# A change to a kernel

A Trainium2 kernel in raw Bass. Each change is traced through the code before it is run; then its result is given, and at the end why.

## The inputs

From the reference program:

~~~python
kernel_name = 'mk_seq_preln_d1_jaxref_r8_a8c573'
_drawn_inputs = setup_inputs
def setup_inputs(seed: int=0):
    np.random.seed(seed)
    _w = jnp.asarray
    def _L0_attn_setup():
        import jax, jax.numpy as jnp
        import numpy as np
        B, T, E, H = (2, 256, 128, 16)
        D = E // H
        key = jax.random.key(seed)
        k = jax.random.split(key, 6)
        return {'x': jax.random.normal(k[0], (B, T, E), dtype=jnp.float32), 'w_att_val': jax.random.normal(k[1], (H, D, D), dtype=jnp.float32) * (6.0 / D) ** 0.5, 'wv_w': jax.random.normal(k[2], (E, E), dtype=jnp.float32) * E ** (-0.5), 'wv_b': jnp.zeros((E,), dtype=jnp.float32), 'out_w': jax.random.normal(k[3], (E, E), dtype=jnp.float32) * E ** (-0.5), 'out_b': jnp.zeros((E,), dtype=jnp.float32)}
    _L0_attn_in = _L0_attn_setup()
    def _L0_ffn_setup():
        import jax, jax.numpy as jnp
        import numpy as np
        B, T, C, E, K, CAP, H = (8, 256, 128, 8, 2, 512, 512)
        key = jax.random.key(seed)
        ks = jax.random.split(key, 6)
        s = 0.02
        return {'x': jax.random.normal(ks[0], (B, T, C), jnp.float32), 'rw1': s * jax.random.normal(ks[1], (C, H), jnp.float32), 'rb1': jnp.zeros((H,), jnp.float32), 'rw2': s * jax.random.normal(ks[2], (H, E), jnp.float32), 'rb2': jnp.zeros((E,), jnp.float32), 'ew1': s * jax.random.normal(ks[3], (E, C, H), jnp.float32), 'eb1': jnp.zeros((E, H), jnp.float32), 'ew2': s * jax.random.normal(ks[4], (E, H, C), jnp.float32), 'eb2': jnp.zeros((E, C), jnp.float32)}
    _L0_ffn_in = _L0_ffn_setup()
    _d = {'L0_attn_x': _L0_attn_in['x'], 'L0_attn_w_att_val': _L0_attn_in['w_att_val'], 'L0_attn_wv_w': _L0_attn_in['wv_w'], 'L0_attn_wv_b': _L0_attn_in['wv_b'], 'L0_attn_out_w': _L0_attn_in['out_w'], 'L0_attn_out_b': _L0_attn_in['out_b'], 'L0_ffn_rw1': _L0_ffn_in['rw1'], 'L0_ffn_rb1': _L0_ffn_in['rb1'], 'L0_ffn_rw2': _L0_ffn_in['rw2'], 'L0_ffn_rb2': _L0_ffn_in['rb2'], 'L0_ffn_ew1': _L0_ffn_in['ew1'], 'L0_ffn_eb1': _L0_ffn_in['eb1'], 'L0_ffn_ew2': _L0_ffn_in['ew2'], 'L0_ffn_eb2': _L0_ffn_in['eb2']}
    _x0 = _d['L0_attn_x']
    _d['L0_attn_x'] = jax.random.normal(jax.random.fold_in(jax.random.key(seed), 1), (8, 512, 128), dtype=_x0.dtype)
    del _x0
    return _d
def setup_inputs(seed=0):
    import zlib
    import numpy as np
    out = dict(_drawn_inputs(seed))
    spreads = {'L0_attn_wv_b': (0.0, 0.1),
     'L0_attn_out_b': (0.0, 0.1),
     'L0_ffn_rb1': (0.0, 0.1),
     'L0_ffn_rb2': (0.0, 0.1),
     'L0_ffn_eb1': (0.0, 0.757),
     'L0_ffn_eb2': (0.0, 0.1)}
    factors = {'L0_ffn_ew1': 2.693}
    for name, (base, spread) in spreads.items():
        noise = np.random.default_rng([zlib.crc32(name.encode()), seed]).standard_normal(out[name].shape)
        drawn = base * np.exp(spread * noise) if base else spread * noise
        out[name] = jnp.asarray(drawn.astype(out[name].dtype))
    for name, factor in factors.items():
        out[name] = (out[name] * factor).astype(out[name].dtype)
    return out
~~~

## The kernel

This version passes the check below. Parts that the changes do not touch are left out, as marked.

~~~python
from contextlib import ExitStack
import concourse.bass as bass
from concourse import mybir
F32 = mybir.dt.float32
BF16 = mybir.dt.bfloat16
I32 = mybir.dt.int32
U32 = mybir.dt.uint32
ALU = mybir.AluOpType
ACT = mybir.ActivationFunctionType
AXIS = mybir.AxisListType
P = 128
NB, T, C = 8, 512, 128
NH, D = 16, 8
TT = T // P
# ... lines 15 to 20 left out
NE, CAP, HID = 8, 512, 512
HC = HID // P
NTOK = NB * T
REC = C + 2
RECS = 3
SCALE = float(D) ** -0.5
EPS = 1e-5
DROPPED = float(1 << 20)
SLOTS = 8
UNITS = HG * TT
# ... lines 31 to 58 stand in the diff
    for at_g, at_j, name, reader, ahead, part in SMALL:
        if (at_g, at_j) == (g, j):
            i = G - 1 if name == "avT" else b + ahead
# ... lines 62 to 68 stand in the diff
    return (G + 1, j + PAIRS - 2) if j < 2 else (G + 2, j - 2)
FIRST, LAST = -2 * GB, NG + 2 * GB
def turns():
    act, dve = {}, {}
    for G in range(FIRST, LAST):
        for j in range(SLOTS):
            if live(G, NG):
                for i in range(2):
                    act["exp", G, 2 * j + i] = len(act)
            X, u = plain_of(G, j)
            if live(X, NG):
                for i in range(2):
                    dve["plain", X, 2 * u + i] = len(dve)
            for name, reader, i, part in small_uses(G, j):
                mine = act if reader == "act" else dve
                mine[name, i, part] = len(mine)
    return act, dve
ACT_TURN, DVE_TURN = turns()
def act_turn(name, i, part=0):
    return ACT_TURN[name, i, part] + 1 if i >= 0 else 0
def dve_turn(name, i, part=0):
    return DVE_TURN[name, i, part] + 1 if i >= 0 else 0
def half(i):
    return i // 2
def build(nc, x, w_att, wv_w, wv_b, out_w, out_b, rw1, rb1, rw2, rb2, ew1, eb1, ew2, eb2, out):
# ... lines 94 to 99 left out
    with ExitStack() as ctx:
        def sb(name, shape, dt=F32):
            return ctx.enter_context(nc.sbuf_tensor(name, shape, dt))
        def sem(name):
            return ctx.enter_context(nc.semaphore(name))
        ident = sb("ident", [P, P])
        identb = sb("identb", [P, P], BF16)
        before = sb("before", [P, P], BF16)
# ... lines 108 to 124 left out
        slot_end = sb("slot_end", [P, 1, NE])
        x_all = sb("x_all", [P, NB, TT, C])
        x_bo = sb("x_bo", [P, TT, C])
# ... lines 128 to 131 left out
        zT = sb("zT", [P, T])
# ... lines 133 to 146 left out
        oT = sb("oT", [P, T])
        x2_all = sb("x2_all", [P, NB, TT, C])
# ... lines 149 to 151 left out
        rec = [sb(f"rec{i}", [P, TT, 2, REC]) for i in range(RECS)]
        yT = sb("yT", [P, T])
        hid = sb("hid", [P, HC, T])
        logT = sb("logT", [P, T])
        logits = sb("logits", [P, TT, NE])
        tmp = sb("tmp", [P, TT, NE])
        top = sb("top", [P, 2, TT, 1])
        pick = sb("pick", [P, 2, TT, 1])
        chosen = sb("chosen", [P, 2, TT, NE])
        mask = sb("mask", [P, TT, NE], BF16)
        gap = sb("gap", [P, TT])
# ... lines 163 to 168 stand in the diff
        slot_e = sb("slot_e", [P, 2, TT, NE])
        slot_f = sb("slot_f", [P, 2, TT, 1])
        slot = [sb(f"slot{i}", [P, 2, TT, 1], I32) for i in range(RECS)]
        token = sb("token", [P, 1, TT])
        later = sb("later", [P, 2, TT])
        blank = sb("blank", [P, 1, TT, REC])
        rec_l = [sb(f"rec_l{i}", [P, TT, REC]) for i in range(2)]
# ... lines 176 to 187 left out
        def act_bank(name, i, part=0):
            return ps[:, ACT_TURN[name, i, part] % ACT_BANKS, :]
        def dve_bank(name, i, part=0):
            return ps[:, BANK_ACC + 1 + DVE_TURN[name, i, part] % DVE_BANKS, :]
        att_in, raw_in, loaded, small_in = sem("att_in"), sem("raw_in"), sem("loaded"), sem("small_in")
        bias_in = sem("bias_in")
        x0_in, x_rest_in = sem("x0_in"), sem("x_rest_in")
        rec_blank, y_blank = sem("rec_blank"), sem("y_blank")
        rec_out = [sem(f"rec_out{i}") for i in range(RECS)]
        pool_c, dve_c, act_c, pe_c = sem("pool_c"), sem("dve_c"), sem("act_c"), sem("pe_c")
        act_full, act_read = sem("act_full"), sem("act_read")
        dve_full, dve_read = sem("dve_full"), sem("dve_read")
        av_part, av_out = sem("av_part"), sem("av_out")
        kT_in = [sem(f"kT_in{i}") for i in range(4)]
        qT_in = [sem(f"qT_in{i}") for i in range(2)]
        mT_in = [sem(f"mT_in{i}") for i in range(2)]
        split_k_done, split_done, m_done = sem("split_k_done"), sem("split_done"), sem("m_done")
        stat_a_done, z_done = sem("stat_a_done"), sem("z_done")
        xbo_done, stat_b_done, y_norm = sem("xbo_done"), sem("stat_b_done"), sem("y_norm")
        gap_done, egap_done, mask_done, route_done = (sem("gap_done"), sem("egap_done"), sem("mask_done"),
                                                      sem("route_done"))
        setup_q, split_q, max_q, ln_q, ln2_q, dest_q = (sem("setup_q"), sem("split_q"), sem("max_q"),
# ... lines 210 to 215 stand in the diff
        xT_full, xT_done = sem("xT_full"), sem("xT_done")
        h_full, h_act, h_dve = sem("h_full"), sem("h_act"), sem("h_dve")
        y_tile, y_full, y_bias, y_done, meta_done = sem("y_tile"), sem("y_full"), sem("y_bias"), sem("y_done"), sem("meta_done")
        f_in, done_out = [[sem(f"f_in{k}{c}") for c in range(NB)] for k in range(2)], sem("done_out")
        f_sum, f_done = sem("f_sum"), sem("f_done")
        def landed(sems, X):
            n = len(sems)
# ... lines 223 to 225 left out
        def _(sp):
# ... lines 227 to 234 left out
            def weights_2(e, r):
                sp.dma_start(w2[r][:, :, :], ew2[e].rearrange("(c p) n -> p c n", p=P)).then_inc(w2_in[r], 16)
                sp.dma_start(b2[r][:, :, :], eb2[bass.ds(e, 1), :].rearrange("(a b) c -> a b c", a=1)
                             .broadcast_to([P, 1, C])).then_inc(w2_in[r], 16)
            def stacked(dst):
                return dst[:, :, :].rearrange("p a (t c) -> p (a t) c", c=P)
            def flat(src):
                return src[:, :, :, :, :].rearrange("p a t i c -> p (a t i c)")
            def keys(X):
                sp.wait_ge(split_k_done, X + 1)
                need(sp, act_full, act_turn("exp", X - 4, UNITS - 1))
                sp.dma_start_transpose(stacked(ks[X % 4]), flat(ka[X % 2])).then_inc(kT_in[X % 4], 16)
            def queries(X):
                sp.wait_ge(split_done, X + 1)
                need(sp, dve_full, dve_turn("plain", X - 2, UNITS - 1))
                sp.dma_start_transpose(stacked(qs[X % 2]), flat(qa[X % 4])).then_inc(qT_in[X % 2], 16)
            def queries_less_maxima(X):
                sp.wait_ge(m_done, X + 1)
                need(sp, act_full, act_turn("exp", X - 2, UNITS - 1))
                sp.dma_start_transpose(stacked(qm[X % 2]), flat(qa[X % 4])).then_inc(mT_in[X % 2], 16)
            def blanks(n):
                if n < NE // 2:
                    sp.dma_start(rec_d.rearrange("(p e n) r -> p e n r", p=P, n=TT)[:, 2 * n:2 * n + 2, :, :],
                                 blank[:, :, :, :].broadcast_to([P, 2, TT, REC])).then_inc(rec_blank, 16)
# ... lines 259 to 261 left out
            for G in range(FIRST, LAST):
                if live(G + 3, NG):
                    keys(G + 3)
                    queries(G + 3)
                if live(G + 1, NG):
# ... lines 267 to 270 left out
                if live(G, NE // 2 + NB):
                    blanks(G)
                if live(G - NE // 2 - NB, 2):
# ... lines 274 to 276 left out
            def rows(e, r):
# ... lines 278 to 280 left out
            def expert(e, r):
                rows(e, r)
# ... lines 283 to 286 left out
            for i in range(RECS):
                sp.wait_ge(rec_out[i], 16 * 2 * TT * ((NB - 1 - i) // RECS + 1))
            rows(0, 0)
            rows(1, 1)
# ... lines 291 to 299 left out
        def _(pe):
# ... lines 301 to 316 left out
            def score(G, j, i):
# ... lines 318 to 320 left out
                need(pe, act_read, act_turn("exp", G, 2 * j + i) - ACT_BANKS)
                head = slice(STACK * i, STACK * i + STACK)
                pe.matmul(act_bank("exp", G, 2 * j + i), ks[G % 4][head, pair, st * P:(st + 1) * P],
                          qm[G % 2][head, pair, :], start=True, stop=True).then_inc(act_full, 1)
            def plain(X, u, i):
# ... lines 326 to 329 left out
                need(pe, dve_read, dve_turn("plain", X, 2 * u + i) - DVE_BANKS)
                head = slice(STACK * i, STACK * i + STACK)
                pe.matmul(dve_bank("plain", X, 2 * u + i), qs[X % 2][head, pair, tt * P:(tt + 1) * P],
                          ks[X % 4][head, pair, :], start=True, stop=True).then_inc(dve_full, 1)
            def values(G, st):
                if st == 0:
                    need(pe, av_out, G)
                    pe.wait_ge(act_read, act_turn("qv", G // GB, 1))
                pe.wait_ge(act_read, act_turn("exp", G, HG * st + HG - 1))
# ... lines 339 to 346 left out
            def small(name, reader, i, part):
                if reader == "act":
                    need(pe, act_read, act_turn(name, i, part) - ACT_BANKS)
# ... lines 350 to 356 left out
                elif name == "oT":
                    pe.wait_ge(dve_read, dve_turn("avT", GB * i + GB - 1))
# ... lines 359 to 363 left out
                elif name == "yT":
                    for tt in range(TT):
                        pe.wait_ge(y_norm, TT * i + tt + 1)
                        mm = pe.transpose(bank[:, tt * P:(tt + 1) * P], rec[i % RECS][:, tt, 0, 0:C], ident[:, :])
                elif name == "qv":
                    pe.wait_ge(act_read, act_turn("zT", i))
                    for n in range(2):
                        tt = 2 * part + n
                        mm = pe.matmul(bank[:, n * 2 * C:(n + 1) * 2 * C], zT[:, tt * P:(tt + 1) * P],
                                       w_qv[:, :, :].rearrange("p a c -> p (a c)"), start=True, stop=True)
                elif name == "out":
                    pe.wait_ge(act_read, act_turn("oT", i))
                    for tt in range(TT):
                        mm = pe.matmul(bank[:, tt * C:(tt + 1) * C], oT[:, tt * P:(tt + 1) * P], w_out[:, :],
                                       start=True, stop=True)
                elif name == "hid":
                    pe.wait_ge(loaded, 16 * 3)
                    pe.wait_ge(act_read, act_turn("yT", i))
                    mm = pe.matmul(bank, rw1_s[:, part * P:(part + 1) * P], yT[:, :], start=True, stop=True)
                elif name == "logT":
                    pe.wait_ge(act_read, act_turn("hid", i, HC - 1))
                    for c in range(HC):
                        mm = pe.matmul(bank[32 * c:32 * c + 32, :], rw2_s[:, c, :], hid[:, c, :],
                                       start=True, stop=True)
                elif name == "logit":
                    pe.wait_ge(act_read, act_turn("logT", i))
                    for tt in range(TT):
                        mm = pe.matmul(bank[:, tt * NE:(tt + 1) * NE], logT[:, tt * P:(tt + 1) * P],
                                       picker[:, :], start=True, stop=True)
                elif name == "rank":
                    pe.wait_ge(mask_done, i + 1)
                    for tt in range(TT):
                        pe.matmul(bank[:, 0:TT * NE], before[:, :],
                                  mask[:, tt:tt + 1, :].broadcast_to([P, TT, NE]), start=(tt == 0), stop=False)
                    for tt in range(TT - 1):
                        pe.matmul(bank[:, (tt + 1) * NE:TT * NE], identb[:, :],
                                  mask[:, tt:tt + 1, :].broadcast_to([P, TT - 1 - tt, NE]),
# ... lines 401 to 404 left out
                mm.then_inc(act_full if reader == "act" else dve_full, 1)
            for G in range(FIRST, LAST):
                for j in range(SLOTS):
# ... lines 408 to 412 left out
                    for i in range(2):
                        if live(G, NG):
                            score(G, j, i)
                        if live(X, NG):
                            plain(X, u, i)
                    if j == 1 and live(G - 1, NG):
                        values(G - 1, TT - 1)
                    elif j % 2 and j > 1 and live(G, NG):
# ... lines 421 to 451 left out
            def expert(e, r, last=False):
                first(e, r, (0, 1))
                second(e - 1, 1 - r)
                if not last:
                    rows_T(e + 1, 1 - r)
                first(e, r, (2, 3))
            pe.wait_ge(act_read, len(ACT_TURN))
            pe.wait_ge(dve_read, len(DVE_TURN))
# ... lines 460 to 467 left out
            expert(NE - 1, 1, last=True)
            second(NE - 1, 1)
        @block.scalar
        def _(act):
            act.dma_start(bv_col[:, :], wv_b.rearrange("(c a) -> c a", a=1)).then_inc(small_in, 16)
            act.dma_start(bo_raw[:, :], out_b.rearrange("(a c) -> a c", a=1).broadcast_to([P, C]))\
               .then_inc(small_in, 16)
            act.dma_start(rw1_s[:, :], rw1).then_inc(loaded, 16)
            act.dma_start(rb2_row[:, :], rb2.rearrange("(a c) -> a c", a=1).broadcast_to([P, NE]))\
# ... lines 477 to 485 left out
            def exps(G, j):
                st, pair = j // 2, j % 2
                need(act, av_part, TT * (G - 1) + st + 1)
                for i in range(2):
                    act.wait_ge(act_full, act_turn("exp", G, 2 * j + i))
                    act.activation(probs[:, st, 2 * pair + i, :], act_bank("exp", G, 2 * j + i),
                                   ACT.Exp, scale=SCALE).then_inc(act_read, 1)
            def read_out(name, i, part):
                src = act_bank(name, i, part)
# ... lines 495 to 501 stand in the diff
                elif name == "yT":
                    dst = yT[:, :]
                    need(act, act_full, act_turn("hid", i - 1, HC - 1))
                elif name == "qv":
                    tiles = slice(2 * part, 2 * part + 2)
                    both = src.rearrange("p (t a c) -> p t a c", t=2, a=2)
                    need(act, split_done, GB * (i - 1))
                    act.wait_ge(act_full, act_turn(name, i, part))
                    act.activation(q[i % 2][:, tiles, :], both[:, :, 0, :], ACT.Copy)
                    need(act, av_part, TT * GB * (i - 2))
                    dst = va[i % 3][:, tiles, :, 0:D]
                    src = both[:, :, 1, :].rearrange("p t (h d) -> p t h d", d=D)
# ... lines 514 to 519 stand in the diff
                act.wait_ge(act_full, act_turn(name, i, part))
                act.activation(dst, src, func, bias=bias).then_inc(act_read, 1)
            for G in range(FIRST, LAST):
                for j in range(SLOTS):
                    if (G, j) == (-5, 5):
                        raw_weights()
                    if (G, j) == (-3, 6):
                        raw_biases()
                    if live(G, NG):
                        exps(G, j)
                    if j == 1 and live(G - 1, NG):
                        act.wait_ge(av_part, TT * G)
                        need(act, dve_full, dve_turn("avT", G - 2))
                        act.activation(av[:, :], acc, ACT.Copy).then_inc(av_out, 1)
                    for name, reader, i, part in small_uses(G, j):
                        if reader == "act":
                            read_out(name, i, part)
                    at = E_GAP_APART if G // GB == NB else E_GAP
                    if (G % GB, j) == at and live(G // GB - 2, NB):
                        act.wait_ge(gap_done, G // GB - 1)
                        act.activation(e_gap[:, :], gap[:, :], ACT.Exp).then_inc(egap_done, 1)
# ... lines 541 to 554 left out
        def _(v):
# ... lines 556 to 561 left out
            def statistics(src, stat, tiles, q):
                for tt in tiles:
                    v.bn_stats(stat[:, tt, :], src[:, tt, :]).then_inc(q, 1)
# ... lines 565 to 575 left out
            for tt in range(TT):
                v.tensor_scalar(z[0][:, tt, :], x_all[:, 0, tt, :], mv_a[:, 0, tt, 0:1], ln_a[:, 1, 0, tt:tt + 1],
                                ALU.subtract, ALU.mult).then_inc(z_done, 1)
# ... lines 579 to 588 left out
            v.tensor_tensor(bo_row[:, :], acc[:, 0:C], bo_raw[:, :], ALU.add).then_inc(dve_c, 1)
            def read_heads(G):
                b, g = G // GB, G % GB
                t4 = dve_bank("avT", G).rearrange("p (t h c) -> p t h c", t=TT, h=HG)
                need(v, dve_read, dve_turn("avT", G - 1))
                v.wait_ge(dve_full, dve_turn("avT", G))
                v.reciprocal(inv_sum[:, :, :, :], t4[:, :, :, D:D + 1]).then_inc(inv_q, 1)
                v.wait_ge(inv_q, G + 1)
                if g == 0:
                    need(v, act_full, act_turn("oT", b - 1))
                v.tensor_tensor(o_tok[:, :, HG * g:HG * g + HG, :], t4[:, :, :, 0:D],
                                inv_sum[:, :, :, :].broadcast_to([P, TT, HG, D]), ALU.mult).then_inc(dve_read, 1)
            def read_out(b):
                v.wait_ge(xbo_done, b + 1)
                v.wait_ge(dve_full, dve_turn("out", b))
                v.tensor_tensor(x2_all[:, b, :, :].rearrange("p t c -> p (t c)"), dve_bank("out", b),
                                x_bo[:, :, :].rearrange("p t c -> p (t c)"), ALU.add).then_inc(dve_read, 1)
            def normalise_last(k):
                r = rec[k % RECS]
                v.wait_ge(rec_out[k % RECS], 16 * 2 * TT * (k // RECS))
                v.wait_ge(stat_b_done, k + 1)
                v.wait_ge(ln2_q, 3 * k + 2)
                for tt in range(TT):
# ... lines 612 to 620 stand in the diff
                    ins.then_inc(route_q, 1)
                def last():
                    v.wait_ge(route_q, n)
                def largest(k):
                    step(v.tensor_reduce(top[:, k, :, :], logits[:, :, :], AXIS.X, ALU.max))
                def at_largest(k):
                    step(v.tensor_tensor(tmp[:, :, :], logits[:, :, :], top[:, k, :, :].broadcast_to([P, TT, NE]),
                                         ALU.is_equal))
                def numbered(k):
                    step(v.tensor_tensor(tmp[:, :, :], tmp[:, :, :], falling[:, :, :].broadcast_to([P, TT, NE]),
                                         ALU.mult))
                def first_place(k):
                    step(v.tensor_reduce(pick[:, k, :, :], tmp[:, :, :], AXIS.X, ALU.max))
                def one_hot(k):
                    step(v.tensor_tensor(chosen[:, k, :, :], falling[:, :, :].broadcast_to([P, TT, NE]),
                                         pick[:, k, :, :].broadcast_to([P, TT, NE]), ALU.is_equal))
                if h == 1:
                    v.wait_ge(pool_c, 4)
                    v.wait_ge(loaded, 16 * 3)
                    v.wait_ge(dve_full, dve_turn("logit", i))
                    need(v, egap_done, i)
                    v.tensor_tensor(logits[:, :, :],
                                    dve_bank("logit", i)[:, 0:TT * NE].rearrange("p (t e) -> p t e", t=TT),
                                    rb2_row[:, :].rearrange("p (a e) -> p a e", a=1).broadcast_to([P, TT, NE]),
                                    ALU.add).then_inc(dve_read, 1)
                elif h == 2:
                    v.wait_ge(dve_read, dve_turn("logit", i))
                    largest(0)
                elif h in (3, 9):
                    last()
                    if h == 9:
                        v.tensor_tensor(gap[:, :], top[:, 1, :, 0], top[:, 0, :, 0], ALU.subtract)\
                         .then_inc(gap_done, 1)
                    at_largest(h // 9)
                elif h in (4, 10):
                    last()
                    numbered(h // 10)
                elif h in (5, 11):
                    last()
                    need(v, dest_q, 4 * (i - 1) + 1 if i > 0 else 0)
# ... lines 661 to 666 stand in the diff
                    step(v.scalar_tensor_tensor(out=logits[:, :, :], in0=chosen[:, 0, :, :], scalar=-3.0e38,
                                                in1=logits[:, :, :], op0=ALU.mult, op1=ALU.add))
                elif h == 8:
                    last()
# ... lines 671 to 677 stand in the diff
                    v.wait_ge(egap_done, i + 1)
# ... lines 679 to 687 stand in the diff
                    v.wait_ge(dve_full, dve_turn("rank", i))
                    ranks = dve_bank("rank", i)
                    step(v.tensor_tensor(pos[:, :, :], ranks[:, 0:TT * NE].rearrange("p (t e) -> p t e", t=TT),
                                         taken[:, :, :].broadcast_to([P, TT, NE]), ALU.add))
                    last()
                    v.tensor_tensor(taken[:, 0, :], ranks[:, TT * NE:(TT + 1) * NE], taken[:, 0, :], ALU.add)\
                     .then_inc(dve_read, 1)
                elif h == 17:
                    last()
                    step(v.tensor_tensor(over[:, :, :], pos[:, :, :], slot_end[:, :, :].broadcast_to([P, TT, NE]),
                                         ALU.is_ge))
                elif h == 18:
                    last()
                    step(v.scalar_tensor_tensor(out=addr[:, :, :, :].rearrange("p a t e -> p (a t) e"),
                                                in0=over[:, :, :], scalar=DROPPED, in1=pos[:, :, :],
                                                op0=ALU.mult, op1=ALU.add))
                elif h == 19:
                    last()
                    step(v.tensor_tensor(slot_e[:, :, :, :], chosen[:, :, :, :],
                                         addr[:, :, :, :].broadcast_to([P, 2, TT, NE]), ALU.mult))
                elif h == 20:
                    last()
                    step(v.tensor_reduce(slot_f[:, :, :, :], slot_e[:, :, :, :], AXIS.X, ALU.add))
                elif h == 21:
                    last()
                    v.tensor_copy(slot[i % RECS][:, :, :, :], slot_f[:, :, :, :]).then_inc(route_done, 1)
            def maximum(X, u):
                pair, tt = u // TT, u % TT
                if u == 0:
                    need(v, m_done, X - 1)
                for i in range(2):
                    v.wait_ge(dve_full, dve_turn("plain", X, 2 * u + i))
                    v.tensor_reduce(neg_max[X % 2][:, pair, tt, i, :], dve_bank("plain", X, 2 * u + i), AXIS.X,
                                    ALU.max, negate=True).then_inc(dve_read, 1)
            def side_work(G, j):
# ... lines 723 to 728 stand in the diff
                        read_out(n)
                    elif name == "logit":
                        route(n, 1)
                    elif name == "rank":
# ... lines 733 to 744 stand in the diff
                            normalise_last(k)
                if live(i, NB):
                    for h in (ROUTE_APART if i == NB - 2 else ROUTE).get((g, j), ()):
                        route(i, h)
            for G in range(FIRST, LAST):
                for j in range(SLOTS):
                    X, u = plain_of(G, j)
                    if live(X, NG):
                        maximum(X, u)
                    side_work(G, j)
            def routing_of(e, r):
                v.wait_ge(rl_in[r], 16 * (half(e) + 1))
                need(v, y_out[r], 16 * TT * half(e))
                v.tensor_copy(meta[r][:, :, :].bitcast(I32), rec_l[r][:, :, C:C + 2].bitcast(I32))\
                 .then_inc(meta_done, 1)
            def expert(e, r):
                routing_of(e, r)
                need(v, y_full, 2 * (e - 1))
                for c in range(2, HC):
                    v.wait_ge(h_full, HC * e + c + 1)
                    v.tensor_scalar(hT[r][:, c, :], ps[:, 2 + c, :], b_hid[:, bass.ds(HC * e + c, 1)], 0.0,
                                    ALU.add, ALU.max).then_inc(h_dve, 1)
            def weigh(e, r):
                need(v, y_out[r], 16 * TT * half(e))
                v.wait_ge(meta_done, e + 1)
                for h in range(2):
                    tiles = slice(2 * h, 2 * h + 2)
                    v.wait_ge(y_full, 2 * e + h + 1)
                    v.tensor_tensor(yb[r][:, tiles, :], ps[:, 6 + h, 0:2 * C].rearrange("p (t c) -> p t c", t=2),
                                    b2[r][:, :, :].broadcast_to([P, 2, C]), ALU.add).then_inc(y_bias, 1)
                    v.wait_ge(y_bias, 2 * e + h + 1)
                    for n in range(2 * h, 2 * h + 2):
                        v.tensor_tensor(y[r][:, n, :], yb[r][:, n, :],
                                        meta[r][:, n, 0:1].broadcast_to([P, C]), ALU.mult).then_inc(y_done, 1)
            def weigh_last(e, r):
                need(v, y_out[r], 16 * TT * half(e))
                v.wait_ge(meta_done, e + 1)
                for n in range(TT):
                    v.wait_ge(y_tile, n + 1)
                    v.tensor_tensor(yb[r][:, n, :], ps[:, 2 + n, 0:C], b2[r][:, 0, :], ALU.add).then_inc(y_bias, 1)
                    v.wait_ge(y_bias, 2 * e + n + 1)
                    v.tensor_tensor(y[r][:, n, :], yb[r][:, n, :],
                                    meta[r][:, n, 0:1].broadcast_to([P, C]), ALU.mult).then_inc(y_done, 1)
# ... lines 788 to 794 left out
            for c in range(NB):
                v.wait_ge(f_in[0][c], 16)
                v.tensor_tensor(f_y[c][:, 0, :, :], x2_all[:, c, :, :], f_y[c][:, 0, :, :], ALU.add).then_inc(f_sum, 1)
            for c in range(NB):
                v.wait_ge(f_in[1][c], 16)
                v.wait_ge(f_sum, c + 1)
                v.tensor_tensor(f_y[c][:, 1, :, :], f_y[c][:, 0, :, :], f_y[c][:, 1, :, :], ALU.add).then_inc(f_done, 1)
        @block.gpsimd
        def _(pool):
# ... lines 804 to 814 left out
            pool.tensor_scalar(ln_a[:, 0, 0, :], mv_a[:, 0, :, 1], 1.0, EPS, ALU.mult, ALU.add).then_inc(ln0_q, 1)
# ... lines 816 to 819 left out
            finished(pool.tensor_copy(blocks, w_small[:, :].rearrange("p (a e) -> p a e", a=1)
                                      .broadcast_to([P, NH, D])))
            finished(pool.affine_select(out=blocks, in_=blocks, compare_op=ALU.is_ge, fill=0.0, base=0,
                                     pattern=[[-D, NH], [0, D]], channel_multiplier=1))
            pool.affine_select(out=blocks, in_=blocks, compare_op=ALU.is_ge, fill=0.0, base=D - 1,
# ... lines 825 to 827 left out
            def router_constants():
# ... lines 829 to 840 left out
                pool.iota(taken[:, 0, :], pattern=[[CAP, NE]], base=0, channel_multiplier=0,
                          allow_small_or_imprecise_dtypes=True)
                pool.iota(slot_end[:, 0, :], pattern=[[CAP, NE]], base=CAP, channel_multiplier=0,
# ... lines 844 to 849 left out
                pool.tensor_copy(bv_all[:, :], bv_col[:, :].broadcast_to([P, P])).then_inc(pool_c, 1)
            def split(X, n, whole, dst, places_1, places_2, place_3, ready):
                steps_before = 6 * X + 3 * n
                parts = dst[:, :, :, :, 0:MROW].rearrange("p a t i (s d) -> p (a t i) s d", d=D)
# ... lines 854 to 858 left out
                def repeated(tile, times):
                    return by_head(tile).rearrange("p n (s d) -> p n s d", s=1)                        .broadcast_to([P, TT * HG, times, D])
                part_2 = parts[:, :, places_2, :]
                pool.tensor_scalar(by_pair(part_1), whole, 1.0, 0.0, ALU.mult, ALU.add).then_inc(split_q, 1)
                pool.wait_ge(split_q, steps_before + 1)
                pool.tensor_scalar(parts[:, :, places_1, :], repeated(part_1, 3), 1.0, 0.0, ALU.mult, ALU.add)
                pool.tensor_tensor(by_pair(left), whole, by_pair(part_1), ALU.subtract).then_inc(split_q, 1)
                pool.wait_ge(split_q, steps_before + 2)
                pool.tensor_scalar(part_2, repeated(left, 2), 1.0, 0.0, ALU.mult, ALU.add).then_inc(split_q, 1)
                pool.wait_ge(split_q, steps_before + 3)
                pool.tensor_tensor(parts[:, :, place_3, :], by_head(left), part_2[:, :, 0, :], ALU.subtract)                    .then_inc(ready, 1)
# ... lines 870 to 876 left out
            def split_queries(X):
# ... lines 878 to 881 left out
                pool.wait_ge(act_read, act_turn("qv", b, 1))
                whole = q[b % 2][:, :, :].rearrange("p t (a c) -> p a t c", c=2 * D)[:, 2 * i:2 * i + 2, :, :]
                split(X, 1, whole, qa[X % 4], slice(0, 5, 2), slice(1, 4, 2), 5, split_done)
            def maxima(X):
                m, into = neg_max[X % 2], qa[X % 4]
                pool.wait_ge(*landed(qT_in, X))
                pool.wait_ge(dve_read, dve_turn("plain", X, UNITS - 1))
                pool.tensor_scalar(into[:, :, :, :, MROW:MROW + 1], m[:, :, :, :, :], 1.0, 0.0, ALU.mult, ALU.add)                    .then_inc(max_q, 1)
                pool.wait_ge(max_q, X + 1)
                pool.tensor_tensor(into[:, :, :, :, MROW + 1:MROW + 2], m[:, :, :, :, :],
                                   into[:, :, :, :, MROW:MROW + 1], ALU.subtract).then_inc(m_done, 1)
            def scales(mv, ln, halves, sem_q, i):
                pool.tensor_scalar(ln(0), mv(1), 1.0, EPS, ALU.mult, ALU.add).then_inc(sem_q, 1)
                pool.tensor_scalar(ln(2), mv(0), -1.0, 0.0, ALU.mult, ALU.add).then_inc(sem_q, 1)
# ... lines 896 to 902 left out
            def normalise_in(b):
                need(pool, split_k_done, GB * (b - 1))
                need(pool, act_full, act_turn("zT", b - 2))
                for tt in range(TT):
                    pool.tensor_scalar(z[b % 2][:, tt, :], x_all[:, b, tt, :], ln_a[:, 2, b, tt:tt + 1],
                                       ln_a[:, 1, b, tt:tt + 1], ALU.add, ALU.mult).then_inc(z_done, 1)
            def normalise_sum(k):
                r = rec[k % RECS]
                pool.wait_ge(stat_b_done, k + 1)
                need(pool, rec_out[k % RECS], 16 * 2 * TT * (k // RECS))
                need(pool, act_full, act_turn("yT", k - 2))
                if k == NB - 1:
                    pool.tensor_scalar(ln_b[:, 0, :], mv_b[:, :, 1], 1.0, EPS, ALU.mult, ALU.add).then_inc(ln2_q, 1)
# ... lines 916 to 919 left out
                for tt in range(TT if k < NB - 1 else 0):
                    pool.tensor_scalar(r[:, tt, :, 0:C], x2_all[:, k, tt:tt + 1, :].broadcast_to([P, 2, C]),
                                       ln_b[:, 2, tt:tt + 1], ln_b[:, 1, tt:tt + 1], ALU.add, ALU.mult)                        .then_inc(y_norm, 1)
            def destinations(k):
                pool.wait_ge(mask_done, k + 1)
                pool.tensor_tensor(later[:, 0, :], pick[:, 0, :, 0], pick[:, 1, :, 0], ALU.subtract)
                pool.tensor_tensor(later[:, 1, :], pick[:, 1, :, 0], pick[:, 0, :, 0], ALU.subtract)\
                    .then_inc(dest_q, 1)
                pool.wait_ge(dest_q, 4 * k + 1)
                pool.tensor_scalar(later[:, :, :], later[:, :, :], 0.0, float(NTOK), ALU.is_lt, ALU.mult)\
                    .then_inc(dest_q, 1)
                pool.wait_ge(dest_q, 4 * k + 2)
                pool.tensor_tensor(later[:, :, :], later[:, :, :], token[:, :, :].broadcast_to([P, 2, TT]), ALU.add)\
                    .then_inc(dest_q, 1)
                pool.wait_ge(dest_q, 4 * k + 3)
                pool.tensor_scalar(rec[k % RECS][:, :, :, C + 1].rearrange("p t c -> p c t").bitcast(I32),
                                   later[:, :, :], 1.0, 0.0, ALU.mult, ALU.add)
# ... lines 937 to 942 stand in the diff
                for n in rows:
                    tt, c = n // 2, n % 2
                    pool.indirect_dma_start(
                        out=rec_d, out_offset=bass.IndirectOffsetOnAxis(
# ... lines 947 to 954 stand in the diff
            for G in range(FIRST, LAST):
                b, g = G // GB, G % GB
                if live(G + 3, NG):
                    split_keys(G + 3)
                    if G == -3:
                        router_constants()
# ... lines 961 to 966 stand in the diff
                    scales_in(slice(1, NB), 0)
                if g == (2 if b < 0 else 0) and live(b + 1, NB - 1):
                    normalise_in(b + 2)
                if g == 3 and live(b, NB):
# ... lines 971 to 980 stand in the diff
                    pool.wait_ge(y_done, TT * e + n + 1)
                    pool.indirect_dma_start(
                        out=y_d, out_offset=bass.IndirectOffsetOnAxis(
                            ap=meta[r][:, n, 1:2].bitcast(U32), axis=0),
                        in_=y[r][:, n, :], in_offset=None, bounds_check=2 * NTOK - 1,
                        oob_is_err=False).then_inc(y_out[r], 16)
            pool.wait_ge(y_blank, 16 * 2 * NB)
# ... lines 988 to 1011 left out
~~~

## The check

Each version is built for the chip and then run in the instruction-level simulator with its race detector on. The run must end, and the outputs must be finite and agree with the reference within bounds. A version can fail by a data race, a semaphore race, a deadlock, NaN or inf, wrong values, a read of memory that it has not written, or a refusal by the build. The simulator fills memory that was never written with NaN and refuses most reads of bytes that still belong to an earlier tile.

## Change 1, to the kernel above

~~~diff
--- before.py
+++ after.py
@@ -31,28 +31,32 @@
 PAIRS = HG * TT // 2
 ACT_BANKS, BANK_ACC, DVE_BANKS = 4, 4, 3
 SMALL = [
-    (0, 0, "qv", "act", 1, 1), (0, 2, "logit", "dve", -2, 0), (0, 4, "avT", "dve", 0, 0), (0, 6, "oT", "act", -1, 0),
-    (1, 0, "out", "dve", -1, 0), (1, 2, "zT", "act", 2, 0), (1, 4, "avT", "dve", 0, 0), (1, 6, "qv", "act", 2, 0),
-    (2, 0, "yT", "act", -1, 0), (2, 2, "hid", "act", -1, 0), (2, 4, "avT", "dve", 0, 0), (2, 6, "hid", "act", -1, 1),
-    (3, 0, "hid", "act", -1, 2), (3, 2, "hid", "act", -1, 3), (3, 4, "avT", "dve", 0, 0), (3, 4, "rank", "dve", -2, 0),
-    (3, 6, "logT", "act", -1, 0),
+    (0, 0, "qv", "act", 1, 1), (0, 2, "logT", "act", -2, 0), (0, 4, "avT", "dve", 0, 0), (0, 6, "oT", "act", -1, 0),
+    (1, 0, "out", "act", -1, 0), (1, 2, "logit", "dve", -2, 0), (1, 4, "avT", "dve", 0, 0), (1, 6, "zT", "act", 2, 0),
+    (2, 0, "qv", "act", 2, 0), (2, 2, "yT", "act", -1, 0), (2, 4, "avT", "dve", 0, 0), (2, 6, "hid", "act", -1, 0),
+    (3, 0, "hid", "act", -1, 1), (3, 2, "hid", "act", -1, 2), (3, 4, "avT", "dve", 0, 0), (3, 4, "rank", "act", -2, 0),
+    (3, 6, "hid", "act", -1, 3),
 ]
 SMALL_APART = [
-    (1, 6, "rank", "dve", -2, 0), (3, 4, "zT", "act", 2, 0), (3, 6, "qv", "act", 2, 0),
+    (0, 4, "logit", "dve", -2, 0), (1, 0, "out", "dve", -1, 0),
+    (1, 6, "rank", "dve", -2, 0), (3, 4, "rank", "dve", -2, 0), (3, 4, "zT", "act", 2, 0), (3, 6, "qv", "act", 2, 0),
 ]
-ROUTE = {(0, 3): (2, 3), (0, 5): (4, 5), (0, 6): (6,), (0, 7): (7,),
-         (2, 0): (8,), (2, 1): (9,), (2, 2): (10,), (2, 3): (11,), (2, 5): (12,), (2, 6): (13,),
-         (3, 0): (14,), (3, 1): (15,), (3, 5): (17, 18), (3, 6): (19, 20), (3, 7): (21,)}
-ROUTE_APART = {(0, 3): (2, 3), (0, 5): (4, 5, 6, 7), (0, 6): (8, 9, 10), (0, 7): (11, 12, 13),
+ROUTE = {(1, 3): (2, 3), (1, 6): (4,), (1, 7): (5,),
+         (2, 0): (6,), (2, 1): (7,), (2, 2): (8,), (2, 3): (9,), (2, 6): (10,), (2, 7): (11,),
+         (3, 0): (12,), (3, 1): (13,), (3, 2): (14,), (3, 3): (15,), (3, 6): (16,),
+         (3, 7): (17, 18, 19, 20, 21)}
+ROUTE_APART = {(0, 5): (2, 3, 4, 5), (0, 6): (6, 7, 8), (0, 7): (9, 10, 11), (1, 3): (12, 13),
                (1, 5): (14, 15), (1, 7): (17, 18, 19, 20, 21)}
-E_GAP, E_GAP_APART = (2, 4), (1, 1)
+E_GAP, E_GAP_APART = (2, 5), (1, 1)
 def live(i, n):
     return 0 <= i < n
 def need(eng, sem, count):
     if count > 0:
         eng.wait_ge(sem, count)
 def apart(name, i, part):
-    return (name, i) == ("rank", NB - 2) or name in ("zT", "qv") and part == 0 and i in (0, 1)
+    if (name, i) in (("logit", NB - 2), ("out", NB - 1)):
+        return True
+    return name == "rank" and i in (NB - 2, NB - 1) or name in ("zT", "qv") and part == 0 and i in (0, 1)
 def small_uses(G, j):
     b, g = G // GB, G % GB
     uses = []
@@ -62,7 +66,8 @@
             if live(i, NG if name == "avT" else NB) and not apart(name, i, part):
                 uses.append((name, reader, i, part))
     for at_g, at_j, name, reader, ahead, part in SMALL_APART:
-        if (at_g, at_j) == (g, j) and apart(name, b + ahead, part):
+        last_but_one = (name, at_g) == ("rank", 1)
+        if (at_g, at_j) == (g, j) and apart(name, b + ahead, part) and (name != "rank" or last_but_one == (b == NB)):
             uses.append((name, reader, b + ahead, part))
     return uses
 def plain_of(G, j):
@@ -163,6 +168,8 @@
         e_gap = sb("e_gap", [P, TT])
         den = sb("den", [P, TT])
         taken = sb("taken", [P, 1, NE])
+        ranks_s = sb("ranks_s", [P, (TT + 1) * NE])
+        half_e = sb("half_e", [P, 2, TT, NE // 2])
         pos = sb("pos", [P, TT, NE])
         over = sb("over", [P, TT, NE])
         addr = sb("addr", [P, 1, TT, NE])
@@ -210,6 +217,7 @@
                                                         sem("ln_q"), sem("ln2_q"), sem("dest_q"))
         ln0_q, half_set = sem("ln0_q"), sem("half_set")
         st_q, st2_q, inv_q, route_q = sem("st_q"), sem("st2_q"), sem("inv_q"), sem("route_q")
+        x2_done, gates_done, places_q = sem("x2_done"), sem("gates_done"), sem("places_q")
         def two(name):
             return [sem(f"{name}{r}") for r in range(2)]
         w1_in, w2_in, rl_in, y_out = two("w1_in"), two("w2_in"), two("rl_in"), two("y_out")
@@ -495,7 +503,7 @@
                 func, bias = ACT.Copy, 0.0
                 if name == "oT":
                     dst = oT[:, :]
-                    need(act, dve_full, dve_turn("out", i - 1))
+                    need(act, act_full, act_turn("out", i - 1))
                 elif name == "zT":
                     dst = zT[:, :]
                     need(act, act_full, act_turn("qv", i - 1, 1))
@@ -514,6 +522,11 @@
                 elif name == "hid":
                     dst, func, bias = hid[:, part, :], ACT.Relu, b_hid[:, NE * HC + part:NE * HC + part + 1]
                     need(act, act_full, act_turn("logT", i - 1))
+                elif name == "out":
+                    dst = x2_all[:, i, :, :].rearrange("p t c -> p (t c)")
+                elif name == "rank":
+                    dst, src = ranks_s[:, :], src[:, 0:(TT + 1) * NE]
+                    need(act, route_done, i)
                 elif name == "logT":
                     dst = logT[:, :]
                     need(act, dve_full, dve_turn("logit", i - 1))
@@ -612,9 +625,10 @@
                     v.tensor_scalar(r[:, tt, :, 0:C], x2_all[:, k, tt:tt + 1, :].broadcast_to([P, 2, C]),
                                     mv_b[:, tt, 0:1], ln_b[:, 1, tt:tt + 1], ALU.subtract, ALU.mult)\
                      .then_inc(y_norm, 1)
-            CHAIN = 20
             def route(i, h):
-                n = CHAIN * i + (0, 0, 0, 1, 2, 3, 4, 5, 6, 7, 8, 9, 10, 11, 11, 12, 13, 16, 17, 18, 19, 20)[h]
+                by_pool = i < NB - 2
+                n = 13 * i + (20 - 13) * (i == NB - 1)
+                n += (0, 0, 0, 1, 2, 3, 4, 5, 6, 7, 8, 9, 10, 11, 11, 12, 13, 16, 17, 18, 19, 20)[h]
                 def step(ins):
                     nonlocal n
                     n += 1
@@ -661,6 +675,7 @@
                     first_place(h // 11)
                 elif h in (6, 12):
                     last()
+                    need(v, route_done, i)
                     one_hot(h // 12)
                 elif h == 7:
                     last()
@@ -671,7 +686,10 @@
                     largest(1)
                 elif h == 13:
                     last()
-                    need(v, dve_full, dve_turn("rank", i - 1))
+                    if i <= NB - 2:
+                        need(v, act_full, act_turn("rank", i - 1))
+                    else:
+                        v.wait_ge(dve_full, dve_turn("rank", i - 1))
                     v.tensor_tensor(mask[:, :, :], chosen[:, 0, :, :], chosen[:, 1, :, :], ALU.add)\
                      .then_inc(mask_done, 1)
                 elif h == 14:
@@ -679,9 +697,15 @@
                     step(v.tensor_scalar(den[:, :], e_gap[:, :], 1.0, None, ALU.add))
                 elif h == 15:
                     last()
-                    step(v.reciprocal(den[:, :], den[:, :]))
+                    need(v, rec_out[i % RECS], 16 * 2 * TT * (i // RECS))
+                    step(v.reciprocal(rec[i % RECS][:, :, 0, C] if by_pool else den[:, :], den[:, :]))
+                elif h == 16 and by_pool:
+                    last()
+                    v.tensor_tensor(rec[i % RECS][:, :, 1, C], e_gap[:, :], rec[i % RECS][:, :, 0, C], ALU.mult)\
+                     .then_inc(gates_done, 1)
                 elif h == 16:
                     last()
+                    v.wait_ge(route_done, i)
                     need(v, rec_out[i % RECS], 16 * 2 * TT * (i // RECS))
                     step(v.tensor_copy(rec[i % RECS][:, :, 0, C], den[:, :]))
                     step(v.tensor_tensor(rec[i % RECS][:, :, 1, C], e_gap[:, :], den[:, :], ALU.mult))
@@ -723,6 +747,8 @@
                 b, g = G // GB, G % GB
                 k, i = b - 1, b - 2
                 for name, reader, n, part in small_uses(G, j):
+                    if reader != "dve":
+                        continue
                     if name == "avT":
                         read_heads(n)
                     elif name == "out":
@@ -733,12 +759,15 @@
                         route(n, 16)
                 if live(k, NB) and g == 1:
                     x2 = x2_all[:, k, :, :]
-                    if j == 1:
-                        v.wait_ge(dve_read, dve_turn("out", k))
+                    if j == 3:
+                        if k < NB - 1:
+                            v.wait_ge(x2_done, k + 1)
+                        else:
+                            v.wait_ge(dve_read, dve_turn("out", k))
                         statistics(x2, stat_b, (0, 1), st2_q)
-                    elif j == 2:
+                    if j == (5 if k < NB - 1 else 3):
                         statistics(x2, stat_b, (2, 3), st2_q)
-                    elif j == 3:
+                    if j == (6 if k < NB - 1 else 3):
                         need(v, y_norm, TT * k)
                         gather(stat_b, mv_b, st2_q, k, stat_b_done)
                         if k == NB - 1:
@@ -937,6 +966,42 @@
                 pool.tensor_scalar(token[:, :, :], token[:, :, :], 1.0, float(T), ALU.mult, ALU.add)\
                     .then_inc(dest_q, 1)
                 pool.wait_ge(dest_q, 4 * k + 4)
+            def work_out_places(k):
+                def last(n):
+                    pool.wait_ge(places_q, 9 * k + n)
+                end = slot_end[:, :, :].broadcast_to([P, TT, NE])
+                rows = addr[:, 0, :, :]
+                pool.wait_ge(act_read, act_turn("rank", k))
+                pool.tensor_tensor(pos[:, :, :], ranks_s[:, 0:TT * NE].rearrange("p (t e) -> p t e", t=TT),
+                                   taken[:, :, :].broadcast_to([P, TT, NE]), ALU.add).then_inc(places_q, 1)
+                last(1)
+                pool.tensor_tensor(taken[:, 0, :], ranks_s[:, TT * NE:(TT + 1) * NE], taken[:, 0, :], ALU.add)
+                pool.tensor_tensor(over[:, :, :], pos[:, :, :], end, ALU.subtract).then_inc(places_q, 1)
+                last(2)
+                pool.tensor_scalar(over[:, :, :], over[:, :, :], 0.0, DROPPED, ALU.is_ge, ALU.mult)\
+                    .then_inc(places_q, 1)
+                last(3)
+                pool.tensor_tensor(rows, over[:, :, :], pos[:, :, :], ALU.add).then_inc(places_q, 1)
+                last(4)
+                pool.tensor_tensor(slot_e[:, :, :, :], chosen[:, :, :, :],
+                                   addr[:, :, :, :].broadcast_to([P, 2, TT, NE]), ALU.mult).then_inc(places_q, 1)
+                last(5)
+                pool.tensor_tensor(half_e[:, :, :, :], slot_e[:, :, :, 0:4], slot_e[:, :, :, 4:8], ALU.add)\
+                    .then_inc(places_q, 1)
+                last(6)
+                pool.tensor_tensor(half_e[:, :, :, 0:2], half_e[:, :, :, 0:2], half_e[:, :, :, 2:4], ALU.add)\
+                    .then_inc(places_q, 1)
+                last(7)
+                pool.tensor_tensor(slot_f[:, :, :, :], half_e[:, :, :, 0:1], half_e[:, :, :, 1:2], ALU.add)\
+                    .then_inc(places_q, 1)
+                last(8)
+                need(pool, rec_out[k % RECS], 16 * 2 * TT * (k // RECS))
+                pool.tensor_scalar(slot[k % RECS][:, :, :, :], slot_f[:, :, :, :], 1.0, 0.0, ALU.mult, ALU.add)\
+                    .then_inc(places_q, 1)
+                last(9)
+                pool.wait_ge(gates_done, k + 1)
+                pool.tensor_scalar(slot_f[:, 0, 0, :], slot_f[:, 0, 0, :], 1.0, 0.0, ALU.mult, ALU.add)\
+                    .then_inc(route_done, 1)
             def dispatch(k, rows):
                 pool.wait_ge(route_done, k + 1)
                 pool.wait_ge(rec_blank, 16 * (NE // 2))
@@ -947,8 +1012,13 @@
                             ap=slot[k % RECS][:, c, tt, :].bitcast(U32), axis=0),
                         in_=rec[k % RECS][:, tt, c, :], in_offset=None, bounds_check=NE * CAP - 1,
                         oob_is_err=False).then_inc(rec_out[k % RECS], 16)
+            def add_residual(k):
+                x2 = x2_all[:, k, :, :]
+                pool.wait_ge(act_read, act_turn("out", k))
+                pool.wait_ge(xbo_done, k + 1)
+                pool.tensor_tensor(x2, x2, x_bo[:, :, :], ALU.add).then_inc(x2_done, 1)
             def add_bias(b):
-                need(pool, dve_read, dve_turn("out", b - 1))
+                need(pool, x2_done, b)
                 pool.tensor_tensor(x_bo[:, :, :], x_all[:, b, :, :],
                                    bo_row[:, :].rearrange("p (a c) -> p a c", a=1).broadcast_to([P, TT, C]),
                                    ALU.add).then_inc(xbo_done, 1)
@@ -961,6 +1031,10 @@
                     split_queries(G + 3)
                 if live(G + 1, NG):
                     maxima(G + 1)
+                if g == 1 and live(b - 1, NB - 1):
+                    add_residual(b - 1)
+                if g == 1 and live(b - 4, NB):
+                    dispatch(b - 4, range(6, 8))
                 if g == 1 and live(b - 1, NB):
                     normalise_sum(b - 1)
                 if G == -2:
@@ -971,10 +1045,13 @@
                     if b == 0:
                         pool.wait_ge(dve_c, 3)
                     add_bias(b)
-                if live(b - 3, NB):
-                    dispatch(b - 3, range(2 * g, 2 * g + 2))
+                if live(b - 3, NB - 2) and g == 0:
+                    work_out_places(b - 3)
+                if live(b - 3, NB) and g > 1:
+                    dispatch(b - 3, (range(0, 4), range(4, 6))[g - 2])
                 if live(b - 2, NB) and g == 3:
                     destinations(b - 2)
+            dispatch(NB - 2, range(6, 8))
             dispatch(NB - 1, range(2 * TT))
             def scatter(e, r):
                 for n in range(TT):
~~~

### Trace

1. The diff, in order:
 - `SMALL`, `SMALL_APART`: small products move slots; `out` and `rank` go to ACT banks, except `out` 7 and `rank` 6 and 7.
 - `ROUTE`, `ROUTE_APART`, `E_GAP`: new slots for the DVE routing steps and for ACT's `Exp` of `gap`. `ROUTE` gains `(3, 6): (16,)`.
 - `apart`, `small_uses`: select the exceptions.
 - New SBUF `ranks_s` [128, 40] and `half_e` [128, 2, 4, 4], 160 + 128 bytes per partition. New semaphores `x2_done`, `gates_done`, `places_q`.
 - ACT `read_out`: `oT` waits on `act_full`; `out` goes to `x2_all`, `rank` to `ranks_s`.
 - `route`: a base of 13 per batch, `by_pool`, waits on `route_done`, gates into `rec`, a second h 16 branch.
 - `side_work`: skips non-DVE uses; statistics move to slots 3, 5, 6.
 - Pool: `work_out_places`, `add_residual`, and a new order for `dispatch`.

2. Are the tables consistent? 32 groups and `2 * GB` give LAST = 40. `rank` i ≤ 5 is at g 3, j 4, b = i + 2 (i = 5: G = 31). `rank` 6: (1, 6), b = 8, `last_but_one == (b == NB)` is True == True, G = 33. `rank` 7: (3, 4), b = 9, False == False, G = 39; its (1, 6) entry gives True == False and is skipped. `logit` 6 falls at G = 32, j 4, after `logT` 6 at j 2. `out` 7 falls at G = 33, j 0. The turn tables and both readers use the same `small_uses` order, so the turns match.

3. Does the `out` path hold? ACT writes `x2_all[k]` and incs `act_read`. `add_residual(k)` waits for that turn and `xbo_done`, then incs `x2_done`. DVE waits `x2_done >= k + 1` for k < 7, and `dve_read` of `out` 7 for k = 7. `add_bias(b)` overwrites `x_bo` after `need(pool, x2_done, b)`; for b = 7 seven residuals (0 to 6) have been issued, the last at b = 7, g 1. Ordered.

4. Can Pool and DVE wait on each other at g 1? Pool's `normalise_sum(k)` waits `stat_b_done`, from DVE slot 6 (slot 3 for k = 7). DVE up to there needs plain products of G+1 and G+2, whose keys and queries Pool split in earlier iterations, and `add_residual`, which stands first. `dest_q` for h 5 comes from g 3 of the previous batch. There is no cycle.

5. Pool's chain for k = 0..5: `places_q` climbs 9 per batch: pos 1, over 2, over 3, rows 4, slot_e 5, half_e 6 and 7, slot_f 8, slot 9. Every dependent read has its `last(n)`. The `taken` update has no increment, but the following `over` instruction on Pool has one, and each core takes its share in order with the same partitions. `half_e[..., 0:2]` is written over its own first input exactly. All of it is SBUF, legal for Pool; PSUM is read by ACT into `ranks_s` first. The initial `taken` comes from `router_constants`; it is ordered through DVE's `pool_c` wait, `mask_done`, PE and `act_read`. `chosen` is rewritten at h 6 only after `route_done` i.

6. Are the gates ordered with dispatch and `e_gap`? h 15 writes `rec[...][:, :, 0, C]` after `rec_out`; h 16 waits for it and incs `gates_done`; Pool waits `gates_done >= k + 1` before `route_done`. DVE h 6 of the next batch waits `route_done`, then h 9 incs `gap_done`, and only then does ACT rewrite `e_gap`. That closes.

7. `route_q` counts. By Pool: steps at h 2..12 except h 13 make 11, plus h 14 and 15: 13. Batch 6 base 78, 20 steps, ending at 98. Batch 7 base 13·7 + 7 = 98. Both agree, provided each h runs once.

8. Does each h run once? For i ≤ 5, `rank` has reader "act" and `continue` skips it, so h 16 comes only from `ROUTE` (3, 6). For i = 6, `ROUTE_APART` has no 16; the `rank` use at (1, 6) calls `route(n, 16)`. For i = 7, `rank` is a DVE use at G = 39, j 4, so `side_work` calls `route(7, 16)`. The loop below picks `(ROUTE_APART if i == NB - 2 else ROUTE)`: i = 7 takes `ROUTE`, which at (3, 6) calls `route(7, 16)` again. `live(7, NB)` holds, G = 39 < 40, and the branch has no guard.

9. The second call by hand. First call at j 4: `last()` waits 111; the copy makes 112, the gate 113, `pos` 114; `last()` waits 114; then `taken` is rewritten with an increment on `dve_read` only. Second call at j 6: n is again 111, already passed; `route_done >= 7`, `rec_out` and `dve_full` are already met. Copy 115, gate 116, then `pos` reads `taken`. Nothing on DVE waits for the first call's `taken` write, and slot 5 of G = 39 holds no DVE work.

10. Its `last()` asks for 114, met by the first call, so it does not wait for the new `pos`. Then h 17 at j 7 has n = 98 + 16 = 114 and also passes at once: `over` reads `pos` while its second writer is covered only by 117. Steps h 18 to 20 wait on counts three too low as well. The Trainium skill says, on the VectorE page, that a read after write on the same engine is not made safe by the DRAIN. These are unordered pairs on SBUF.

11. Consequences in value: `taken` gets batch 7's totals before the second `pos`, shifting its places. With 8192 choices and capacity 512 per expert, most late rows may be dropped anyway, so the numeric effect could be small. The extra `dve_read` increment comes after the last turn and strands nobody.

12. Weighing: the Pool chain and residual path are ordered. The repeated h 16 for batch 7 is certain on every schedule, and its first effect is the unawaited read of `taken`, then that of `pos`. The race detector should report a data race before any comparison of values; wrong values stand second, and a complaint about semaphores third.

Verdict before the run: it fails with a data race (chance of passing: 5 in 100).

### Result

The version deadlocked.

~~~text
DeadlockException: Deadlock detected!
simulate(): machine quiescent with 36 timeline(s) still parked — deadlock:
  core 0 I-1843: parked on SemWait { wait: SyncWait { sync_type: semaphore, id: 119, ant_name: Some("dve_read"), wait_mode: sem_ge_imm, wait_value: Some(233), wait_reg: None }, receive_overhead_ns: 29 }
  core 0 I-213: parked on SemWait { wait: SyncWait { sync_type: semaphore, id: 118, ant_name: Some("dve_full"), wait_mode: sem_ge_imm, wait_value: Some(236), wait_reg: None }, receive_overhead_ns: 0 }
  core 0 I-5074: parked on SemWait { wait: SyncWait { sync_type: semaphore, id: 120, ant_name: Some("av_part"), wait_mode: sem_ge_imm, wait_value: Some(48), wait_reg: None }, receive_overhead_ns: 4 }
  core 0 I-6901: parked on SemWait { wait: SyncWait { sync_type: semaphore, id: 153, ant_name: Some("route_q"), wait_mode: sem_ge_imm, wait_value: Some(16), wait_reg: None }, receive_overhead_ns: 7 }
[cut]
~~~

## Trying a fix

The wait on `route_q` for 16 is the DVE's, in h 17 of batch 0: n is 13 * 0 + 16. Steps h 2 to 15 of a `by_pool` batch give 13 increments and its h 16 gives none, so 16 never comes. `ROUTE[(3, 7)]`, reached at G = 11, still calls h 17 to 21 for every batch, though the change moved that work to `work_out_places` for batches 0 to 5. The DVE stops after 232 reads: PE lacks `dve_read` 233, SP `dve_full` 236 and ACT `av_part` 48, all belonging to G = 12. The shared table has a second slip, which step 8 found: `(3, 6): (16,)` repeats h 16 for batch 7. A repair must give h 16 from the table to `by_pool` batches alone, and h 17 to 21 to the last two alone. The loop that reads both tables can settle both.

~~~diff
--- before.py
+++ after.py
@@ -775,5 +775,6 @@
                 if live(i, NB):
                     for h in (ROUTE_APART if i == NB - 2 else ROUTE).get((g, j), ()):
-                        route(i, h)
+                        if h < 16 or (h == 16) == (i < NB - 2):
+                            route(i, h)
             for G in range(FIRST, LAST):
                 for j in range(SLOTS):
~~~

Batches 0 to 5 then issue 13 counted steps and the gate, and Pool alone works out their places and raises `route_done`. Batch 6 keeps its 20 steps, from 78 to 98, and batch 7 runs h 16 once from its `rank` use, then h 17 to 21 at slot 7. No count or space total moves. The remaining risk is a fault in the Pool chain, which the deadlock kept from running past its start, or in a left-out line; the printed waits there recount as ordered. Chance of passing: 87 in 100.

The patched version passed the check.

The run confirms that the guard ends the deadlock and that the version passes, though not on a chip. It cures the fault and gives up nothing of the change. The h 16 half was not tested alone. "For every batch" is wrong: batch 6 takes `ROUTE_APART`. Nor had Pool reached the start of its chain: `maxima(13)`, before `work_out_places(0)` in the loop, waits for `dve_read` 236.

## Why change 1 failed

The rule comes from the code: a wait whose count is not yet reached needs increments that can still be issued. Here every later increment of `route_q` stands behind the wait on DVE itself, and no other engine increments that semaphore in the printed lines.

Before the change `CHAIN = 20` held for every batch: each ran the h 16 that steps three times, so the count stood at 16 when h 17 asked for it. A chip would hang too, since the same count is never reached (not run).

The trace in hindsight. Step 7's counts are right, but it stopped short: "Both agree, provided each h runs once" compared batch bases but not the waits inside a batch. Step 8 then checked only h 16, though `(3, 7): (17, 18, 19, 20, 21)` shares the unguarded loop. Step 5 took Pool's chain as the only one for k = 0 to 5. Setting the 13 increments against h 17's wait in batch 0 would have shown the hang.

The repeated h 16 of batch 7 (steps 8 to 10) is in the code, and the patched version removes it. It lies at G = 39, far past the stop at G = 11, so step 12's "certain on every schedule" is false: no schedule reaches it. Its race was never reached in a run.

Without the hang, h 17 to 21 of batches 0 to 5 would also write `over`, `addr`, `slot_e` and `slot_f` beside Pool and increment `route_done` a second time. No step saw this, and step 12's "the Pool chain and residual path are ordered" is false for the Pool chain.

To carry over. When a chain of steps moves to another engine for some batches only, list every step the old engine's table still calls in those batches, and compare each step's wait with the increments left there.
